# A change to a kernel

A Trainium2 kernel in raw Bass. Each change is traced through the code before it is run; then its result is given, and at the end why.

## The inputs

From the reference program:

~~~python
kernel_name = 'mk_macaron_d1_jaxref_r8_0d8d45'
~~~

The reference program's inputs, by name, type and shape:

~~~text
L0_attn_x: float32 [2, 1024, 128]
L0_attn_Wq: float32 [128, 128]
L0_attn_Wk: float32 [128, 128]
L0_attn_Wv: float32 [128, 128]
L0_ffn_Wqkv: float32 [6, 128, 3072]
L0_ffn_q_scale: float32 [6, 64]
L0_ffn_k_scale: float32 [6, 64]
L0_ffn_Wo: float32 [6, 1024, 128]
L0_ffn_ln_g: float32 [6, 128]
L0_ffn_ln_b: float32 [6, 128]
L0_ffn_W1: float32 [6, 128, 682]
L0_ffn_b1: float32 [6, 682]
L0_ffn_W2: float32 [6, 341, 128]
L0_ffn_b2: float32 [6, 128]
~~~

## The kernel

This version passes the check below. Parts that the changes do not touch are left out, as marked.

~~~python
import math
from contextlib import ExitStack
import numpy as np
import concourse.bass as bass
from concourse import mybir
F32 = mybir.dt.float32
BF16 = mybir.dt.bfloat16
I32 = mybir.dt.int32
ALU = mybir.AluOpType
ACT = mybir.ActivationFunctionType
AX = mybir.AxisListType
P = 128
SEQS, SEQ = 2, 1024
TPS = SEQ // P
TILES = SEQS * TPS
LAYERS = 6
HEADS, DH, WIN = 16, 64, 32
INNER = HEADS * DH
GH = 4
GROUPS = HEADS // GH
PAIRS = HEADS // 2
GW = GH * DH
SPAN = WIN + P
UNROLL = 2 * GROUPS
ITERS = TILES // 2
SLOTS = TILES * GROUPS
HID = 341
HCH = [(0, 128), (128, 128), (256, HID - 256)]
CT = 4
CHUNKS = TILES // CT
LAG_T, LAG_S, LAG_EXP, LAG_PT, LAG_AV, LAG_WO = 3, 4, 5, 6, 7, 8
LAG_TAIL = 5
NEG = -1.0e30
MAGIC = 0x5F3759DF
NEWTON = 3
RN_STEPS = 3 + 3 * NEWTON
NORM = 1.0 / math.sqrt(128.0)
def build(nc, x, wq, wk, wv, wqkv, qk_rows, qk_swap_rows, wo, ln_g, ln_b, w1, b1, w2, b2,
          rope_cos, rope_sin, ident, masks, out):
    with ExitStack() as ctx:
        def sb(name, shape, dt=F32):
            return ctx.enter_context(nc.sbuf_tensor(name, shape, dt))
        def ps(name):
            return ctx.enter_context(nc.psum_tensor(name, [P, 512], F32))
        def sem(name):
            return ctx.enter_context(nc.semaphore(name))
        X = sb("X", [P, TILES, P])
        XO = sb("XO", [P, TILES, P])
        XSA = sb("XSA", [P, TILES + 1, P])
        XSF = sb("XSF", [P, TILES + 1, P])
        IDF = sb("IDF", [P, P])
        IDB = sb("IDB", [P, P], BF16)
        MRAW = sb("MRAW", [P, 2, SPAN])
        MASK = sb("MASK", [P, ITERS, 2, SPAN], BF16)
        MASKO = sb("MASKO", [P, 2, SPAN], BF16)
        ROPEC = sb("ROPEC", [P, TPS, P])
        ROPES = sb("ROPES", [P, TPS, P])
        TABC = sb("TABC", [P, TPS, P])
        TABS = sb("TABS", [P, TPS, P])
        QKSC = sb("QKSC", [P, LAYERS, P])
        QKSW = sb("QKSW", [P, LAYERS, P])
        LNG = sb("LNG", [P, LAYERS])
        LNB = sb("LNB", [P, LAYERS])
        B1 = sb("B1", [P, 3, LAYERS, 2])
        B2 = sb("B2", [P, LAYERS, P])
        WQKV = sb("WQKV", [P, GROUPS, 3 * GW])
        WO = sb("WO", [P, PAIRS, P])
        W1 = sb("W1", [P, 2 * HID])
        W2 = sb("W2", [P, 3, P])
        WA = sb("WA", [P, 3, P])
        WAT = sb("WAT", [P, 3, P])
        KEEP = sb("KEEP", [P, ITERS])
        CARRY = sb("CARRY", [P, ITERS, DH])
        LVEC = sb("LVEC", [P, 2])
        BVEC = sb("BVEC", [P, 3, 2])
        B2L = sb("B2L", [P, P])
        XST = sb("XST", [P, 2, P])
        XT = sb("XT", [P, 2, P])
        SQ = sb("SQ", [P, 2, 2 * GW])
        SS = sb("SS", [P, 2, 2 * GH])
        SSC = sb("SSC", [P, 2, 2 * GH])
        HALF = sb("HALF", [P, 2, 2 * GH], I32)
        SEED = sb("SEED", [P, 2, 2 * GH])
        NT = sb("NT", [P, 2 * GH])
        RN = sb("RN", [P, UNROLL, 2 * GH])
        QKC = sb("QKC", [P, 2, 2 * GW])
        QKS = sb("QKS", [P, 2, 2 * GW])
        QKR = sb("QKR", [P, 4, 2 * GW])
        QT = sb("QT", [P, 2, 2, P])
        KT = sb("KT", [P, PAIRS, WIN + 2 * P])
        V = sb("V", [P, 2, INNER])
        VP = sb("VP", [WIN, 2, INNER])
        MX = sb("MX", [P, 2, GH])
        BIAS = sb("BIAS", [P, 2, GH])
        SUM = sb("SUM", [P, 2, GH])
        RSUM = sb("RSUM", [P, 2, GH])
        PR = sb("PR", [P, 4, GH, SPAN])
        PT = sb("PT", [P, 2, GH, P])
        PTP = sb("PTP", [WIN, 2, GH, WIN])
        OT = sb("OT", [P, 2, 2, P])
        ST = sb("ST", [P, TILES, 6])
        MV = sb("MV", [P, TILES, 2])
        LV = sb("LV", [P, TILES])
        LH = sb("LH", [P, TILES], I32)
        LT = sb("LT", [P, TILES])
        RSTD = sb("RSTD", [P, TILES])
        XN = sb("XN", [P, 2, CT, P])
        XNT = sb("XNT", [P, 2, CT * P])
        GL = sb("GL", [P, 3, CT * P])
        HT = sb("HT", [P, 2, 3, CT * P])
        YB = sb("YB", [P, 2, CT, P])
        GXT = TABC
        GQT = XNT[:, :, :].rearrange("p a b -> p (a b)")
        GKT = YB[:, :, :, :].rearrange("p a b c -> p (a b c)")
        GV = XN[:, :, :, :].rearrange("p a b c -> p (a b) c")
        GX = TABS
        GP = V
        GPT = HT[:, :, :, :].rearrange("p a b c -> p (a b c)")[:, 0:2 * SEQ].rearrange("p (a b) -> p a b", a=2)
        GMX = sb("GMX", [P, 2])
        GSUM = sb("GSUM", [P, 2])
        GRS = sb("GRS", [P, 2])
        QKP, VPS, TPS_, SA, SB_, PTPS, AVP, WOP = [ps(n) for n in ("b_qk", "b_v", "b_t", "b_sa", "b_sb", "b_pt", "b_av", "b_wo")]
        SP2 = [SA, SB_]
        XNP, YP = QKP, WOP
        GATE, LIN = [VPS, TPS_, SA], [SB_, PTPS, AVP]
# ... lines 126 to 129 left out
        wqkv_in = sem("wqkv_in")
        ffw_in = sem("ffw_in")
        lvec_ready = sem("lvec_ready")
        tab_ready = sem("tab_ready")
        qk_done = sem("qk_done"); qkv_done = sem("qkv_done"); rotT_done = sem("rotT_done"); scores_done = sem("scores_done")
        probsT_done = sem("probsT_done"); av_done = sem("av_done"); wo_done = sem("wo_done")
        squared = sem("squared"); v_ready = sem("v_ready"); qkT_ready = sem("qkT_ready")
        exp_done = sem("exp_done"); outT_ready = sem("outT_ready")
        rotprod_done = sem("rotprod_done"); summed = sem("summed"); rn_step = sem("rn_step"); max_done = sem("max_done"); bias_ready = sem("bias_ready")
        recip_done = sem("recip_done"); probs_ready = sem("probs_ready"); prevT_ready = sem("prevT_ready")
        probsT_ready = sem("probsT_ready"); vtail_ready = sem("vtail_ready")
        rot_added = sem("rot_added"); rot_ready = sem("rot_ready")
        xs_staged = sem("xs_staged"); xT_done = sem("xT_done"); xT_ready = sem("xT_ready")
        x_tile = sem("x_tile")
        shift_f = [sem(f"shift_f{i}") for i in range(2)]
        x_chunk = sem("x_chunk"); xn_ready = sem("xn_ready"); xnT_done = sem("xnT_done"); xnT_ready = sem("xnT_ready")
        y_done = sem("y_done"); yb_ready = sem("yb_ready")
        shift_a = [sem(f"shift_a{i}") for i in range(2)]
# ... lines 148 to 157 left out
        N_CONST = 13
        def tile_of(p, j):
            return p * 2 + j // GROUPS
        def slot_loop(e, L, half, slots):
            slots(L, half, e.snap(L * ITERS), 0, True, False)
            with e.Fori(1, ITERS) as p:
                slots(L, half, e.snap(L * ITERS + p), p, False, False)
            slots(L, half, e.snap(L * ITERS + ITERS), ITERS, False, True)
        def active(j, lag, first, last):
            return not (first and j < lag) and not (last and j >= lag)
        @block.sync
        def _(sp):
            sp.dma_start(XO[:, :, :], x.rearrange("b (t p) d -> p (b t) d", p=P)).then_inc(const_in, 16)
            sp.dma_start(IDF[:, :], ident).then_inc(const_in, 16)
            sp.dma_start(MRAW[:, :, :], masks).then_inc(const_in, 16)
            sp.dma_start(ROPEC[:, :, :], rope_cos).then_inc(const_in, 16)
# ... lines 174 to 180 left out
            for k, (lo, n) in enumerate(HCH):
                sp.dma_start(B1[0:n, k, :, :], b1[lo:lo + n]).then_inc(const_in, 16)
            def load_attention_weights(layer):
                src = wqkv[bass.ds(layer, 1), :, :].rearrange("a e n -> (a e) n")
                for part in range(3):
                    sp.dma_start(WQKV[:, :, part * GW:(part + 1) * GW],
                                 src[:, part * INNER:(part + 1) * INNER].rearrange("e (g c) -> e g c", g=GROUPS)).then_inc(wqkv_in, 16)
                sp.dma_start(WO[:, :, :], wo[bass.ds(layer, 1), :, :].rearrange("a (q p) n -> p (a q) n", p=P)).then_inc(wqkv_in, 16)
            def plain_wait():
                sp.wait_ge(const_in, 16 * (N_CONST + 3))
# ... lines 191 to 193 left out
            def shift_chunk(c, seen):
                sp.wait_ge(x_chunk, seen)
                plain_wait()
                t = c * CT
                sp.dma_start(XSA[1:P, t:t + CT, DH:P], X[0:P - 1, t:t + CT, DH:P]).then_inc(shift_a[c % 2], 16)
                n = CT - 1 if (t + CT) % TPS == 0 else CT
                sp.dma_start(XSA[0:1, t + 1:t + 1 + n, DH:P], X[P - 1:P, t:t + n, DH:P]).then_inc(shift_a[c % 2], 16)
            for half in range(2):
                for c in range(CHUNKS):
                    n = half * (LAYERS + 1) * CHUNKS + c
                    shift_chunk(c, n + 1)
                with sp.Fori(0, LAYERS) as l:
                    L = half * LAYERS + l
                    sp.wait_ge(x_chunk, sp.snap((half * (LAYERS + 1) + 1 + l) * CHUNKS))
                    plain_wait()
                    sp.dma_start(W1[:, :], w1[bass.ds(l, 1), :, :].rearrange("a e n -> (a e) n")).then_inc(ffw_in, 16)
                    w2l = w2[bass.ds(l, 1), :, :].rearrange("a h n -> (a h) n")
                    sp.dma_start(W2[:, 0:2, :], w2l[0:2 * P, :].rearrange("(k p) n -> p k n", p=P)).then_inc(ffw_in, 16)
                    sp.dma_start(W2[0:HID - 2 * P, 2, :], w2l[2 * P:HID, :]).then_inc(ffw_in, 16)
                    with sp.Fori(0, ITERS) as p:
                        for jt in range(2):
                            t = p * 2 + jt
                            sp.wait_ge(x_tile, sp.snap(L * TILES + p * 2 + jt + 2))
                            plain_wait()
                            sp.dma_start(XSF[1:P, bass.ds(t, 1), DH:P], X[0:P - 1, bass.ds(t, 1), DH:P]).then_inc(shift_f[jt], 16)
                            last_row = X[P - 1:P, bass.ds(t, 1), DH:P] if jt == 0 else CARRY[P - 1:P, bass.ds(p, 1), :]
                            sp.dma_start(XSF[0:1, bass.ds(t + 1, 1), DH:P], last_row).then_inc(shift_f[jt], 16)
                    sp.wait_ge(wo_done, sp.snap(L * SLOTS + SLOTS + 1))
                    plain_wait()
# ... lines 223 to 228 left out
            for c in range(2):
                sp.wait_ge(shift_a[c], 16 * CHUNKS * 2 * (LAYERS + 1))
            sp.wait_ge(wqkv_in, 64 * (2 * LAYERS + 1))
            sp.wait_ge(out_done, 16)
        @block.gpsimd
        def _(pool):
            pool.memset(B1[:, :, :, :], 0.0).then_inc(b1_cleared, 1)
            pool.memset(KEEP[:, :], 1.0).then_inc(const_ready, 1)
            pool.memset(XSA[:, :, :], 0.0).then_inc(const_ready, 1)
            pool.memset(XSF[:, :, :], 0.0).then_inc(const_ready, 1)
            pool.memset(KT[:, :, :], 0.0).then_inc(const_ready, 1)
            pool.memset(VP[:, :, :], 0.0).then_inc(const_ready, 1)
            pool.wait_ge(const_ready, 1)
            pool.memset(KEEP[:, TPS // 2 - 1:ITERS:TPS // 2], 0.0).then_inc(const_ready, 1)
            pool.wait_ge(const_in, 16 * (N_CONST + 3))
            pool.wait_ge(const_ready, 6)
            def slots(L, half, U, p, first, last):
                S, T = pool.snap(U * UNROLL), pool.snap(U * 2)
                for j in range(UNROLL):
                    if not last:
                        pool.wait_ge(rotprod_done, S + j + 1)
                        if not (first and j < 4):
                            pool.wait_ge(rotT_done, S + (j - 3))
                        pool.tensor_tensor(QKR[:, j % 4, :], QKC[:, j % 2, :], QKS[:, j % 2, :], ALU.add).then_inc(rot_added, 1)
                    if active(j, LAG_EXP, first, last):
                        s = j - LAG_EXP
                        pool.wait_ge(recip_done, S + (s + 1))
                        pr = PR[:, s % 4, :, :]
                        pool.tensor_tensor(pr, pr, RSUM[:, s % 2, :].unsqueeze(2).to_broadcast([P, GH, SPAN]), ALU.mult).then_inc(probs_ready, 1)
                    if active(j, 1, first, last):
                        s = j - 1
                        pool.wait_ge(rn_step, pool.snap(S * RN_STEPS + (s + 1) * RN_STEPS))
                        pool.wait_ge(rot_added, S + (s + 1))
                        kk = QKR[:, s % 4, GW:].rearrange("p (h d) -> p h d", h=GH)
                        pool.tensor_tensor(kk, kk, RN[:, s % UNROLL, GH:].unsqueeze(2).to_broadcast([P, GH, DH]), ALU.mult).then_inc(rot_ready, 1)
            for half in range(2):
                with pool.Fori(0, LAYERS) as l:
                    L = half * LAYERS + l
                    if half == 1:
                        pool.wait_ge(outer_done, 2)
                    for tab, rope, sc in ((TABC, ROPEC, QKSC), (TABS, ROPES, QKSW)):
                        pool.tensor_tensor(tab[:, :, :], rope[:, :, :], sc[:, bass.ds(l, 1), :].to_broadcast([P, TPS, P]), ALU.mult).then_inc(tab_ready, 1)
                    slot_loop(pool, L, half, slots)
        @block.tensor
        def _(pe):
# ... lines 274 to 277 left out
            def to_features(L, c):
                pe.wait_ge(xn_ready, pe.snap(L * CHUNKS + (c + 1)))
                if c:
                    pe.wait_ge(xnT_ready, pe.snap(L * CHUNKS + c))
                for i in range(CT):
                    t = nc.tensor.transpose(XNP[:, i * P:(i + 1) * P], XN[:, c % 2, i, :], IDF[:, :])
                t.then_inc(xnT_done, 1)
            def first_tile(count):
                pe.wait_ge(xs_staged, count)
                nc.tensor.transpose(VPS[:, 256:384], XST[:, 0, :], IDF[:, :]).then_inc(xT_done, 1)
            def slots(L, half, U, p, first, last):
                S, T = pe.snap(U * UNROLL), pe.snap(U * 2)
                S2 = pe.snap(S * 2)
                XB = pe.snap(T + L + half)
                for j in range(UNROLL):
                    b = j % 2
                    g, par = j % GROUPS, j // GROUPS
                    if not last:
                        if g == 0:
                            pe.wait_ge(xT_ready, XB + par + 1)
                        if not (first and j < 1):
                            pe.wait_ge(rotprod_done, S + j)
                        mm(QKP[:, :], XT[:, par, :], WQKV[:, g, 0:2 * GW], start=True, stop=True).then_inc(qk_done, 1)
                        if not (first and j < 1):
                            pe.wait_ge(v_ready, S + j)
                        mm(VPS[:, 0:GW], XT[:, par, :], WQKV[:, g, 2 * GW:], start=True, stop=True).then_inc(qkv_done, 1)
                    if active(j, LAG_AV, first, last):
                        s = j - LAG_AV
                        q, sg, spar = s % 2, s % GROUPS, (s // GROUPS) % 2
                        pe.wait_ge(probsT_ready, S + (s + 1))
                        pe.wait_ge(prevT_ready, S + (s + 1))
                        for i in range(GH):
                            hh, pr = i % 2, i // 2
                            col = sg * GW + i * DH
                            mm(AVP[DH * hh:DH * hh + DH, pr * P:(pr + 1) * P], V[:, spar, col:col + DH], PT[:, q, hh * 2 + pr, :],
# ... lines 313 to 316 left out
                            last_av = mm(AVP[DH * hh:DH * hh + DH, pr * P:pr * P + WIN], VP[0:WIN, spar, col:col + DH], PTP[0:WIN, q, hh * 2 + pr, :],
                                         start=False, stop=True, skip_group_check=True)
                        last_av.then_inc(av_done, 1)
                    if active(j, LAG_PT, first, last):
                        s = j - LAG_PT
                        pe.wait_ge(probs_ready, S + (s + 1))
                        for i in range(GH):
                            last_pt = nc.tensor.transpose(PTPS[:, i * P:(i + 1) * P], PR[:, s % 4, i, WIN:SPAN], IDF[:, :])
                        last_pt.then_inc(probsT_done, 1)
                    if g == GROUPS - 1 and not last:
                        pe.wait_ge(xs_staged, XB + par + 2)
                        pe.wait_ge(v_ready, S + j + 1)
                        nc.tensor.transpose(VPS[:, 256:384], XST[:, 1 - par, :], IDF[:, :]).then_inc(xT_done, 1)
                    if active(j, LAG_T, first, last):
                        s = j - LAG_T
                        pe.wait_ge(rot_ready, S + (s + 1))
# ... lines 333 to 368 left out
            def ffn(L, half):
                C, C3 = pe.snap(L * CHUNKS), pe.snap(L * (3 * CHUNKS))
                pe.wait_ge(ffw_in, pe.snap(L * 48 + 48))
                def up(c):
                    pe.wait_ge(xnT_ready, C + (c + 1))
                    for k, (lo, n) in enumerate(HCH):
                        if c:
                            pe.wait_ge(hT_ready, C3 + (3 * (c - 1) + k + 1))
                        mm(GATE[k][0:n, :], W1[:, HID + lo:HID + lo + n], XNT[:, c % 2, :], start=True, stop=True)
                        mm(LIN[k][0:n, :], W1[:, lo:lo + n], XNT[:, c % 2, :], start=True, stop=True).then_inc(w1_done, 1)
                def down(c):
                    pe.wait_ge(hT_ready, C3 + (3 * c + 3))
                    if c:
                        pe.wait_ge(yb_ready, C + c)
                    for i in range(CT):
                        for k, (lo, n) in enumerate(HCH):
                            y = mm(YP[:, i * P:(i + 1) * P], HT[0:n, c % 2, k, i * P:(i + 1) * P], W2[0:n, k, :],
                                   start=(k == 0), stop=(k == 2))
                    y.then_inc(y_done, 1)
                for c in range(CHUNKS):
                    up(c)
                    if c + 1 < CHUNKS:
                        to_features(L, c + 1)
                    if c:
                        down(c - 1)
                pe.wait_ge(hT_ready, C3 + (3 * CHUNKS - 2))
                first_tile(pe.snap(L * (TILES + 1) + (TILES + 2 + half)))
                down(CHUNKS - 1)
            def global_attention():
# ... lines 398 to 401 left out
                with pe.Fori(0, SEQS) as q:
                    G = pe.snap(q * TPS)
# ... lines 404 to 415 left out
                    def scores(i):
                        for n in range(2):
                            t = mm([[SA, SB_], [QKP, VPS]][i % 2][n][:, :], GQT[:, i * P:(i + 1) * P], GKT[:, n * 512:(n + 1) * 512], start=True, stop=True)
                        t.then_inc(g_s, 1)
# ... lines 420 to 438 left out
            for half in range(2):
# ... lines 440 to 442 left out
                first_tile(half * (LAYERS * (TILES + 1) + 1) + 1)
                with pe.Fori(0, LAYERS) as l:
                    L = half * LAYERS + l
                    pe.wait_ge(wqkv_in, pe.snap(L * 64 + 64))
                    slot_loop(pe, L, half, slots)
                    ffn(L, half)
        @block.scalar
        def _(act):
            A = nc.scalar.activation
            act.wait_ge(const_ready, 6)
            def first_tile(count):
                act.wait_ge(xT_done, count)
                A(XT[:, 0, :], VPS[:, 256:384], ACT.Copy).then_inc(xT_ready, 1)
            def slots(L, half, U, p, first, last):
                S, T = act.snap(U * UNROLL), act.snap(U * 2)
                S2 = act.snap(S * 2)
                XB = act.snap(T + L + half)
                for j in range(UNROLL):
                    b = j % 2
                    g, par = j % GROUPS, j // GROUPS
                    if not last:
                        act.wait_ge(qk_done, S + j + 1)
                        if not (first and j < 2):
                            act.wait_ge(summed, S + (j - 1))
                        A(SQ[:, b, :], QKP[:, :], ACT.Square).then_inc(squared, 1)
                        act.wait_ge(qkv_done, S + j + 1)
                        if not (first and j < UNROLL):
                            act.wait_ge(av_done, S + (j - UNROLL + 1))
                            act.wait_ge(vtail_ready, S + (j - UNROLL + 1))
                        A(V[:, par, g * GW:(g + 1) * GW], VPS[:, 0:GW], ACT.Copy).then_inc(v_ready, 1)
                    if active(j, LAG_EXP, first, last):
                        s = j - LAG_EXP
                        act.wait_ge(bias_ready, S + (s + 1))
                        if not (first and s < 2):
                            act.wait_ge(probsT_done, S + (s - 1))
                        if not (first and s < 4):
                            act.wait_ge(prevT_ready, S + (s - 3))
                        for hh in range(2):
                            for pr in range(2):
                                i = 2 * hh + pr
                                e = A(PR[:, s % 4, i, :], SP2[hh][:, pr * SPAN:(pr + 1) * SPAN], ACT.Exp, bias=BIAS[:, s % 2, i:i + 1],
                                      scale=RN[:, s % UNROLL, 2 * pr + hh:2 * pr + hh + 1], accum_out=SUM[:, s % 2, i:i + 1])
                            e.then_inc(exp_done, 1)
                    if active(j, LAG_AV, first, last):
                        s = j - LAG_AV
                        act.wait_ge(av_done, S + (s + 1))
                        if not (first and s < 2):
                            act.wait_ge(wo_done, S + s)
                        A(OT[:, s % 2, :, :], AVP[:, 0:2 * P].rearrange("p (a b) -> p a b", a=2), ACT.Copy).then_inc(outT_ready, 1)
                    if active(j, LAG_PT, first, last):
                        s = j - LAG_PT
                        act.wait_ge(probsT_done, S + (s + 1))
                        if not (first and s < 2):
                            act.wait_ge(av_done, S + (s - 1))
                        A(PT[:, s % 2, :, :], PTPS[:, :].rearrange("p (a b) -> p a b", a=GH), ACT.Copy).then_inc(probsT_ready, 1)
                    if g == GROUPS - 1 and not last:
                        act.wait_ge(xT_done, XB + par + 2)
                        A(XT[:, 1 - par, :], VPS[:, 256:384], ACT.Copy).then_inc(xT_ready, 1)
                    if active(j, LAG_T, first, last):
                        s = j - LAG_T
                        sg, spar = s % GROUPS, (s // GROUPS) % 2
                        act.wait_ge(rotT_done, S + (s + 1))
                        if not (first and s < 2):
                            act.wait_ge(scores_done, S2 + (2 * s - 2))
                        A(QT[:, s % 2, :, :], TPS_[:, 0:2 * P].rearrange("p (a b) -> p a b", a=2), ACT.Copy)
                        kps = TPS_[:, 2 * P:4 * P].rearrange("p (a b) -> p a b", a=2)
                        if spar:
                            A(KT[:, sg * 2:sg * 2 + 2, 0:WIN], kps[:, :, P - WIN:P], ACT.Copy, scale=KEEP[:, bass.ds(p + (s // UNROLL), 1)])
                        A(KT[:, sg * 2:sg * 2 + 2, WIN + spar * P:WIN + (spar + 1) * P], kps, ACT.Copy).then_inc(qkT_ready, 1)
            def ffn(L, half):
                C, C3 = act.snap(L * CHUNKS), act.snap(L * (3 * CHUNKS))
                act.wait_ge(lvec_ready, act.snap(L * 3 + 3))
                for c in range(CHUNKS):
                    act.wait_ge(xnT_done, C + (c + 1))
                    if c >= 2:
                        act.wait_ge(w1_done, C3 + 3 * (c - 1))
                    A(XNT[:, c % 2, :], XNP[:, :], ACT.Identity, scale=LVEC[:, 0:1], bias=LVEC[:, 1:2]).then_inc(xnT_ready, 1)
                    for k, (lo, n) in enumerate(HCH):
                        act.wait_ge(w1_done, C3 + (3 * c + k + 1))
                        if c:
                            act.wait_ge(hT_ready, C3 + (3 * (c - 1) + k + 1))
                        A(GL[0:n, k, :], GATE[k][0:n, :], ACT.Gelu, bias=BVEC[0:n, k, 1:2]).then_inc(gelu_ready, 1)
                first_tile(act.snap(L * (TILES + 1) + (TILES + 2 + half)))
            def global_attention():
                act.wait_ge(waT_done, 1)
                A(WAT[:, :, :], SA[:, 0:3 * P].rearrange("p (a b) -> p a b", a=3), ACT.Copy).then_inc(waT_ready, 1)
                with act.Fori(0, SEQS) as q:
                    G = act.snap(q * TPS)
# ... lines 531 to 551 left out
            for half in range(2):
# ... lines 553 to 555 left out
                with act.Fori(0, LAYERS) as l:
                    L = half * LAYERS + l
# ... lines 558 to 560 left out
        def _(dve):
# ... lines 562 to 573 left out
            def link(ins):
                ins.then_inc(ln_link, 1)
                links[1] += 1
            def linked():
                dve.wait_ge(ln_link, links[0] + links[1])
# ... lines 579 to 613 left out
            def statistics(src, lo=0, hi=TILES):
                for _ in statistics_steps(src, lo, hi):
                    pass
            STAT_LINKS = 5 + 3 * NEWTON
            EARLY = TILES - CT
            def normalize(dst, src, t):
                return dve.tensor_scalar(dst, src, MV[:, t, 0:1], RSTD[:, t:t + 1], ALU.subtract, ALU.mult)
            def enter_stack():
                statistics(XO)
                for c in range(CHUNKS):
                    for t in range(c * CT, (c + 1) * CT):
                        dve.tensor_scalar(XSA[:, t, 0:DH], XO[:, t, 0:DH], MV[:, t, 0:1], RSTD[:, t:t + 1], ALU.subtract, ALU.mult)
                        w = normalize(X[:, t, :], XO[:, t, :], t)
                    w.then_inc(x_chunk, 1)
            def norm_chunk(C, c):
                if c >= 2:
                    dve.wait_ge(xnT_done, C + (c - 1))
                for t in range(c * CT, (c + 1) * CT):
                    n = normalize(XN[:, c % 2, t - c * CT, :], XSF[:, t, :], t)
                n.then_inc(xn_ready, 1)
            def ffn_start(L, l, half):
# ... lines 635 to 644 left out
                C = dve.snap(L * CHUNKS)
# ... lines 646 to 648 left out
            def slots(L, half, U, p, first, last, early=None):
                S, T = dve.snap(U * UNROLL), dve.snap(U * 2)
# ... lines 651 to 653 left out
                def rn_steps(s):
                    b, rn = s % 2, RN[:, s % UNROLL, :]
                    k = s * RN_STEPS
                    def after(n):
                        dve.wait_ge(rn_step, R + (k + n))
# ... lines 659 to 668 left out
                    for it in range(NEWTON):
                        yield
                        after(3 + 3 * it)
                        dve.scalar_tensor_tensor(NT[:, :], rn, -0.5, rn, ALU.mult, ALU.mult).then_inc(rn_step, 1)
                        yield
                        after(4 + 3 * it)
                        dve.tensor_tensor(NT[:, :], NT[:, :], SSC[:, b, :], ALU.mult).then_inc(rn_step, 1)
                        yield
                        after(5 + 3 * it)
                        dve.scalar_tensor_tensor(rn, NT[:, :], 1.5, rn, ALU.add, ALU.mult).then_inc(rn_step, 1)
                def slot(j, step):
                    b = j % 2
                    g, par = j % GROUPS, j // GROUPS
                    step()
                    if not last:
# ... lines 684 to 689 left out
                        HF = DH // 2
                        def tab(t, lo, n):
                            v = t[:, bass.ds(tq + par, 1), :].rearrange("p o (a d) -> p (o a) d", a=2)[:, :, lo:lo + n]
                            return v.unsqueeze(2).to_broadcast([P, 2, GH, n])
# ... lines 694 to 696 left out
                        step()
                        dve.tensor_tensor(qs[:, :, :, HF:DH], raw[:, :, :, 0:HF], tab(TABS, HF, HF), ALU.mult).then_inc(rotprod_done, 1)
                        step()
                    if active(j, LAG_EXP, first, last):
                        s = j - LAG_EXP
                        dve.wait_ge(exp_done, S2 + (2 * s + 2))
                        if not (first and s < 2):
# ... lines 704 to 711 left out
                    if active(j, LAG_S, first, last):
# ... lines 713 to 717 left out
                        dve.wait_ge(max_done, S2 + (2 * s + 2))
                        dve.scalar_tensor_tensor(BIAS[:, s % 2, :].rearrange("p (a b) -> p a b", a=2), MX[:, s % 2, :].rearrange("p (a b) -> p a b", a=2), -1.0,
                                                 RN[:, s % UNROLL, 0:GH].rearrange("p (b a) -> p a b", a=2), ALU.mult, ALU.mult).then_inc(bias_ready, 1)
                    step()
                    if not last:
                        dve.tensor_reduce(SS[:, b, :], SQ[:, b, :].rearrange("p (h d) -> p h d", d=DH), AX.X, ALU.add).then_inc(summed, 1)
                    step()
                    if active(j, LAG_TAIL, first, last):
                        s = j - LAG_TAIL
                        sg, spar = s % GROUPS, (s // GROUPS) % 2
                        dve.wait_ge(v_ready, S + (s + 1))
                        if not first:
                            dve.wait_ge(av_done, S + (s - GROUPS + 2))
                        dve.tensor_copy(VP[0:WIN, 1 - spar, sg * GW:(sg + 1) * GW], V[P - WIN:P, spar, sg * GW:(sg + 1) * GW]).then_inc(vtail_ready, 1)
                    step()
                    if active(j, LAG_WO, first, last) and (j - LAG_WO) % GROUPS == GROUPS - 1:
# ... lines 734 to 738 left out
                        odd = (s // GROUPS) % 2
                        dve.tensor_tensor(XSF[:, bass.ds(tt, 1), 0:DH], o[:, :, 0:DH], xt[:, :, 0:DH], ALU.add).then_inc(half_f, 1)
                        if odd:
                            cp = p + (s // UNROLL)
                            rows = slice(P - WIN, P)
                            dve.tensor_tensor(CARRY[rows, bass.ds(cp, 1), :], o[rows, :, DH:P], X[rows, bass.ds(tt, 1), DH:P], ALU.add).then_inc(carried, 1)
                            dve.wait_ge(carried, dve.snap(U * 2 + ((s // UNROLL) * 2 + 1)))
                            dve.tensor_scalar(CARRY[rows, bass.ds(cp, 1), :], CARRY[rows, bass.ds(cp, 1), :], KEEP[rows, bass.ds(cp, 1)], None, ALU.mult).then_inc(carried, 1)
                        step()
                        dve.wait_ge(half_f, T + (s // GROUPS + 1))
                        dve.tensor_tensor(xt, o, xt, ALU.add).then_inc(x_tile, 1)
                    if g == 1 and not last:
                        if first and par == 0:
                            for c in range(2):
                                dve.wait_ge(shift_a[c], dve.snap((L + half + 1) * (16 * CHUNKS)))
                        if not (first and par == 0):
                            dve.wait_ge(xT_done, dve.snap(T + L + half) + par)
                        dve.tensor_scalar(XST[:, 1 - par:2 - par, :], XSA[:, bass.ds(p * 2 + par + 1, 1), :], 1.0, None, ALU.mult).then_inc(xs_staged, 1)
                    if not (last and j):
                        for _ in range(RN_STEPS):
                            step()
# ... lines 760 to 762 left out
            def ffn(L, l, half):
                C, C3 = dve.snap(L * CHUNKS), dve.snap(L * (3 * CHUNKS))
                def update(c):
                    dve.wait_ge(y_done, C + (c + 1))
                    dve.tensor_tensor(YB[:, c % 2, :, :], YP[:, :].rearrange("p (a b) -> p a b", a=CT), B2L[:, :].unsqueeze(1).to_broadcast([P, CT, P]), ALU.add).then_inc(yb_ready, 1)
                    dve.wait_ge(yb_ready, C + (c + 1))
                    tt = slice(c * CT, (c + 1) * CT)
                    dve.tensor_tensor(XSA[:, tt, 0:DH], YB[:, c % 2, :, 0:DH], X[:, tt, 0:DH], ALU.add).then_inc(half_a, 1)
                    dve.wait_ge(half_a, C + (c + 1))
                    dve.tensor_tensor(X[:, tt, :], YB[:, c % 2, :, :], X[:, tt, :], ALU.add).then_inc(x_chunk, 1)
                for c in range(CHUNKS):
                    if c >= 2:
                        dve.wait_ge(y_done, C + (c - 1))
                    for k, (lo, n) in enumerate(HCH):
                        dve.wait_ge(gelu_ready, C3 + (3 * c + k + 1))
                        dve.scalar_tensor_tensor(HT[0:n, c % 2, k, :], LIN[k][0:n, :], BVEC[0:n, k, 0:1], GL[0:n, k, :], ALU.add, ALU.mult).then_inc(hT_ready, 1)
                    if c == 0:
                        norm_chunk(C, 2)
                        for i in range(2):
                            dve.wait_ge(shift_f[i], dve.snap(L * (32 * ITERS) + 32 * ITERS))
                        statistics(XSF, EARLY, TILES)
                        norm_chunk(C, 3)
                    if c == CHUNKS - 1:
                        dve.wait_ge(shift_a[0], dve.snap((half * (LAYERS + 1) + 1 + l) * (16 * CHUNKS) + 32))
                        stage_first()
                    if c:
                        update(c - 1)
                update(CHUNKS - 1)
            def stage_first():
                dve.tensor_scalar(XST[:, 0, :], XSA[:, 0, :], 1.0, None, ALU.mult).then_inc(xs_staged, 1)
            def leave_stack(n):
                dve.wait_ge(x_chunk, n)
                dve.scalar_tensor_tensor(XO[:, :, :], X[:, :, :], 0.5, XO[:, :, :], ALU.mult, ALU.add).then_inc(outer_done, 1)
            def global_attention():
                with dve.Fori(0, SEQS) as q:
                    G = dve.snap(q * TPS)
# ... lines 799 to 804 left out
                    for n, bank in enumerate((TPS_, PTPS)):
                        dve.tensor_copy(GKT[:, n * 512:(n + 1) * 512], bank[:, :]).then_inc(g_projc, 1)
                    dve.tensor_copy(GV[:, 4:8, :], WOP[:, :].rearrange("p (a b) -> p a b", a=4)).then_inc(g_projc, 1)
                    def finish(i):
                        dve.wait_ge(g_av, G + (i + 1))
                        dve.wait_ge(g_rs, G + (i + 1))
                        xt = XO[:, bass.ds(q * TPS + i, 1), :]
                        dve.scalar_tensor_tensor(xt, AVP[:, 0:P].rearrange("p (a b) -> p a b", a=1), GRS[:, i % 2:i % 2 + 1], xt, ALU.mult, ALU.add).then_inc(g_out, 1)
                    for i in range(TPS):
                        dve.wait_ge(g_s, G + (i + 1))
# ... lines 815 to 822 left out
                        dve.wait_ge(g_link, dve.snap((G + i) * 4 + 2))
                        dve.tensor_scalar(GMX[:, i % 2:i % 2 + 1], GMX[:, i % 2:i % 2 + 1], -1.0, None, ALU.mult).then_inc(g_max, 1)
                        dve.wait_ge(g_exp, G + (i + 1))
                        dve.tensor_tensor(GSUM[:, i % 2:i % 2 + 1], BIAS[:, i % 2, 0:1], BIAS[:, i % 2, 1:2], ALU.add).then_inc(g_link, 1)
                        dve.wait_ge(g_link, dve.snap((G + i) * 4 + 3))
                        dve.reciprocal(GRS[:, i % 2:i % 2 + 1], GSUM[:, i % 2:i % 2 + 1]).then_inc(g_link, 1)
                        dve.wait_ge(g_link, dve.snap((G + i) * 4 + 4))
                        dve.tensor_scalar(GRS[:, i % 2:i % 2 + 1], GRS[:, i % 2:i % 2 + 1], NORM, None, ALU.mult).then_inc(g_rs, 1)
                        dve.wait_ge(g_pt, G + (i + 1))
                        if i >= 2:
# ... lines 833 to 836 left out
            for half in range(2):
                if half == 1:
# ... lines 839 to 841 left out
                    global_attention()
                    dve.wait_ge(g_out, TILES)
                    dve.tensor_copy(LT[:, 0:1], ROPEC[:, 0, 0:1]).then_inc(outer_done, 1)
                    for c in range(2):
                        dve.wait_ge(shift_a[c], (LAYERS + 1) * 16 * CHUNKS)
                    enter_stack()
                for c in range(2):
                    dve.wait_ge(shift_a[c], (half * (LAYERS + 1) + 1) * 16 * CHUNKS)
                stage_first()
                with dve.Fori(0, LAYERS) as l:
                    L = half * LAYERS + l
                    dve.wait_ge(tab_ready, dve.snap(L * 2 + 2))
                    early = ffn_start(L, l, half)
# ... lines 855 to 861 left out
    half = np.arange(0, DH, 2, dtype=f)
# ... lines 863 to 873 left out
def mask_constants():
    i, key = np.arange(P)[:, None], np.arange(SPAN)[None, :] - WIN
    seen = (i >= key) & (i - key <= WIN)
    both = np.stack([seen & (key >= 0), seen], 1)
    return np.where(both, 0.0, NEG).astype(np.float32)
def kernel(**inputs):
# ... lines 880 to 895 left out
    args = [nc.dram_tensor(k, v.shape, F32, kind="ExternalInput").ap() for k, v in arrays.items()]
    out = nc.dram_tensor("y", (SEQS, SEQ, P), F32, kind="ExternalOutput").ap()
# ... lines 898 to 901 left out
~~~

## The check

Each version is built for the chip and then run in the instruction-level simulator with its race detector on. The run must end, and the outputs must be finite and agree with the reference within bounds. A version can fail by a data race, a semaphore race, a deadlock, NaN or inf, wrong values, a read of memory that it has not written, or a refusal by the build. The simulator fills memory that was never written with NaN and refuses most reads of bytes that still belong to an earlier tile.

## Change 1, to the kernel above

~~~diff
--- before.py
+++ after.py
@@ -5,6 +5,7 @@
 from concourse import mybir
 F32 = mybir.dt.float32
 BF16 = mybir.dt.bfloat16
+F32R = mybir.dt.float32r
 I32 = mybir.dt.int32
 ALU = mybir.AluOpType
 ACT = mybir.ActivationFunctionType
@@ -63,7 +64,8 @@
         LNB = sb("LNB", [P, LAYERS])
         B1 = sb("B1", [P, 3, LAYERS, 2])
         B2 = sb("B2", [P, LAYERS, P])
-        WQKV = sb("WQKV", [P, GROUPS, 3 * GW])
+        WQH = sb("WQH", [P, GROUPS, 3 * GW], F32R)
+        WQL = sb("WQL", [P, GROUPS, 3 * GW], F32R)
         WO = sb("WO", [P, PAIRS, P])
         W1 = sb("W1", [P, 2 * HID])
         W2 = sb("W2", [P, 3, P])
@@ -75,7 +77,8 @@
         BVEC = sb("BVEC", [P, 3, 2])
         B2L = sb("B2L", [P, P])
         XST = sb("XST", [P, 2, P])
-        XT = sb("XT", [P, 2, P])
+        XTH = sb("XTH", [P, 2, P], F32R)
+        XTL = sb("XTL", [P, 2, P], F32R)
         SQ = sb("SQ", [P, 2, 2 * GW])
         SS = sb("SS", [P, 2, 2 * GH])
         SSC = sb("SSC", [P, 2, 2 * GH])
@@ -85,6 +88,7 @@
         RN = sb("RN", [P, UNROLL, 2 * GH])
         QKC = sb("QKC", [P, 2, 2 * GW])
         QKS = sb("QKS", [P, 2, 2 * GW])
+        WRAW = [SQ, QKC, QKS]
         QKR = sb("QKR", [P, 4, 2 * GW])
         QT = sb("QT", [P, 2, 2, P])
         KT = sb("KT", [P, PAIRS, WIN + 2 * P])
@@ -130,6 +134,7 @@
         wqkv_in = sem("wqkv_in")
         ffw_in = sem("ffw_in")
         lvec_ready = sem("lvec_ready")
+        wq_high = sem("wq_high"); wq_split = sem("wq_split")
         tab_ready = sem("tab_ready")
         qk_done = sem("qk_done"); qkv_done = sem("qkv_done"); rotT_done = sem("rotT_done"); scores_done = sem("scores_done")
         probsT_done = sem("probsT_done"); av_done = sem("av_done"); wo_done = sem("wo_done")
@@ -139,7 +144,7 @@
         recip_done = sem("recip_done"); probs_ready = sem("probs_ready"); prevT_ready = sem("prevT_ready")
         probsT_ready = sem("probsT_ready"); vtail_ready = sem("vtail_ready")
         rot_added = sem("rot_added"); rot_ready = sem("rot_ready")
-        xs_staged = sem("xs_staged"); xT_done = sem("xT_done"); xT_ready = sem("xT_ready")
+        xs_staged = sem("xs_staged"); xT_done = sem("xT_done"); xT_high = sem("xT_high"); xT_low = sem("xT_low")
         x_tile = sem("x_tile")
         shift_f = [sem(f"shift_f{i}") for i in range(2)]
         x_chunk = sem("x_chunk"); xn_ready = sem("xn_ready"); xnT_done = sem("xnT_done"); xnT_ready = sem("xnT_ready")
@@ -183,8 +188,7 @@
             def load_attention_weights(layer):
                 src = wqkv[bass.ds(layer, 1), :, :].rearrange("a e n -> (a e) n")
                 for part in range(3):
-                    sp.dma_start(WQKV[:, :, part * GW:(part + 1) * GW],
-                                 src[:, part * INNER:(part + 1) * INNER].rearrange("e (g c) -> e g c", g=GROUPS)).then_inc(wqkv_in, 16)
+                    sp.dma_start(WRAW[part][:, :, :].rearrange("p a b -> p (a b)"), src[:, part * INNER:(part + 1) * INNER]).then_inc(wqkv_in, 16)
                 sp.dma_start(WO[:, :, :], wo[bass.ds(layer, 1), :, :].rearrange("a (q p) n -> p (a q) n", p=P)).then_inc(wqkv_in, 16)
             def plain_wait():
                 sp.wait_ge(const_in, 16 * (N_CONST + 3))
@@ -242,6 +246,14 @@
             pool.memset(KEEP[:, TPS // 2 - 1:ITERS:TPS // 2], 0.0).then_inc(const_ready, 1)
             pool.wait_ge(const_in, 16 * (N_CONST + 3))
             pool.wait_ge(const_ready, 6)
+            def split_weights(layers):
+                pool.wait_ge(wqkv_in, pool.snap(layers * 64 + 64))
+                for part, raw in enumerate(WRAW):
+                    raw = raw[:, :, :].rearrange("p a b -> p (a b)").rearrange("p (g c) -> p g c", g=GROUPS)
+                    hi, lo = [w[:, :, part * GW:(part + 1) * GW] for w in (WQH, WQL)]
+                    pool.tensor_tensor(hi, raw, KEEP[:, 0:1].unsqueeze(2).to_broadcast([P, GROUPS, GW]), ALU.mult).then_inc(wq_high, 1)
+                    pool.wait_ge(wq_high, pool.snap(layers * 3 + (part + 1)))
+                    pool.tensor_tensor(lo, raw, hi, ALU.subtract).then_inc(wq_split, 1)
             def slots(L, half, U, p, first, last):
                 S, T = pool.snap(U * UNROLL), pool.snap(U * 2)
                 for j in range(UNROLL):
@@ -266,6 +278,7 @@
                     L = half * LAYERS + l
                     if half == 1:
                         pool.wait_ge(outer_done, 2)
+                    split_weights(L)
                     for tab, rope, sc in ((TABC, ROPEC, QKSC), (TABS, ROPES, QKSW)):
                         pool.tensor_tensor(tab[:, :, :], rope[:, :, :], sc[:, bass.ds(l, 1), :].to_broadcast([P, TPS, P]), ALU.mult).then_inc(tab_ready, 1)
                     slot_loop(pool, L, half, slots)
@@ -282,6 +295,10 @@
                 for i in range(CT):
                     t = nc.tensor.transpose(XNP[:, i * P:(i + 1) * P], XN[:, c % 2, i, :], IDF[:, :])
                 t.then_inc(xnT_done, 1)
+            def by_parts(bank, g, par, lo, hi):
+                mm(bank, XTH[:, par, :], WQH[:, g, lo:hi], start=True, stop=False)
+                mm(bank, XTH[:, par, :], WQL[:, g, lo:hi], start=False, stop=False)
+                return mm(bank, XTL[:, par, :], WQH[:, g, lo:hi], start=False, stop=True)
             def first_tile(count):
                 pe.wait_ge(xs_staged, count)
                 nc.tensor.transpose(VPS[:, 256:384], XST[:, 0, :], IDF[:, :]).then_inc(xT_done, 1)
@@ -294,18 +311,20 @@
                     g, par = j % GROUPS, j // GROUPS
                     if not last:
                         if g == 0:
-                            pe.wait_ge(xT_ready, XB + par + 1)
+                            pe.wait_ge(xT_low, XB + par + 1)
                         if not (first and j < 1):
                             pe.wait_ge(rotprod_done, S + j)
-                        mm(QKP[:, :], XT[:, par, :], WQKV[:, g, 0:2 * GW], start=True, stop=True).then_inc(qk_done, 1)
+                        by_parts(QKP[:, :], g, par, 0, 2 * GW).then_inc(qk_done, 1)
                         if not (first and j < 1):
                             pe.wait_ge(v_ready, S + j)
-                        mm(VPS[:, 0:GW], XT[:, par, :], WQKV[:, g, 2 * GW:], start=True, stop=True).then_inc(qkv_done, 1)
+                        by_parts(VPS[:, 0:GW], g, par, 2 * GW, 3 * GW).then_inc(qkv_done, 1)
                     if active(j, LAG_AV, first, last):
                         s = j - LAG_AV
                         q, sg, spar = s % 2, s % GROUPS, (s // GROUPS) % 2
                         pe.wait_ge(probsT_ready, S + (s + 1))
                         pe.wait_ge(prevT_ready, S + (s + 1))
+                        if g == GROUPS - 1 and not last:
+                            pe.wait_ge(xT_low, XB + par + 2)
                         for i in range(GH):
                             hh, pr = i % 2, i // 2
                             col = sg * GW + i * DH
@@ -317,16 +336,15 @@
                             last_av = mm(AVP[DH * hh:DH * hh + DH, pr * P:pr * P + WIN], VP[0:WIN, spar, col:col + DH], PTP[0:WIN, q, hh * 2 + pr, :],
                                          start=False, stop=True, skip_group_check=True)
                         last_av.then_inc(av_done, 1)
+                    if g == GROUPS - 2 and not last:
+                        pe.wait_ge(xs_staged, XB + par + 2)
+                        nc.tensor.transpose(AVP[:, 256:384], XST[:, 1 - par, :], IDF[:, :]).then_inc(xT_done, 1)
                     if active(j, LAG_PT, first, last):
                         s = j - LAG_PT
                         pe.wait_ge(probs_ready, S + (s + 1))
                         for i in range(GH):
                             last_pt = nc.tensor.transpose(PTPS[:, i * P:(i + 1) * P], PR[:, s % 4, i, WIN:SPAN], IDF[:, :])
                         last_pt.then_inc(probsT_done, 1)
-                    if g == GROUPS - 1 and not last:
-                        pe.wait_ge(xs_staged, XB + par + 2)
-                        pe.wait_ge(v_ready, S + j + 1)
-                        nc.tensor.transpose(VPS[:, 256:384], XST[:, 1 - par, :], IDF[:, :]).then_inc(xT_done, 1)
                     if active(j, LAG_T, first, last):
                         s = j - LAG_T
                         pe.wait_ge(rot_ready, S + (s + 1))
@@ -443,7 +461,7 @@
                 first_tile(half * (LAYERS * (TILES + 1) + 1) + 1)
                 with pe.Fori(0, LAYERS) as l:
                     L = half * LAYERS + l
-                    pe.wait_ge(wqkv_in, pe.snap(L * 64 + 64))
+                    pe.wait_ge(wq_split, pe.snap(L * 3 + 3))
                     slot_loop(pe, L, half, slots)
                     ffn(L, half)
         @block.scalar
@@ -452,7 +470,7 @@
             act.wait_ge(const_ready, 6)
             def first_tile(count):
                 act.wait_ge(xT_done, count)
-                A(XT[:, 0, :], VPS[:, 256:384], ACT.Copy).then_inc(xT_ready, 1)
+                A(XTH[:, 0, :], VPS[:, 256:384], ACT.Copy).then_inc(xT_high, 1)
             def slots(L, half, U, p, first, last):
                 S, T = act.snap(U * UNROLL), act.snap(U * 2)
                 S2 = act.snap(S * 2)
@@ -489,15 +507,15 @@
                         if not (first and s < 2):
                             act.wait_ge(wo_done, S + s)
                         A(OT[:, s % 2, :, :], AVP[:, 0:2 * P].rearrange("p (a b) -> p a b", a=2), ACT.Copy).then_inc(outT_ready, 1)
+                    if g == GROUPS - 2 and not last:
+                        act.wait_ge(xT_done, XB + par + 2)
+                        A(XTH[:, 1 - par, :], AVP[:, 256:384], ACT.Copy).then_inc(xT_high, 1)
                     if active(j, LAG_PT, first, last):
                         s = j - LAG_PT
                         act.wait_ge(probsT_done, S + (s + 1))
                         if not (first and s < 2):
                             act.wait_ge(av_done, S + (s - 1))
                         A(PT[:, s % 2, :, :], PTPS[:, :].rearrange("p (a b) -> p a b", a=GH), ACT.Copy).then_inc(probsT_ready, 1)
-                    if g == GROUPS - 1 and not last:
-                        act.wait_ge(xT_done, XB + par + 2)
-                        A(XT[:, 1 - par, :], VPS[:, 256:384], ACT.Copy).then_inc(xT_ready, 1)
                     if active(j, LAG_T, first, last):
                         s = j - LAG_T
                         sg, spar = s % GROUPS, (s // GROUPS) % 2
@@ -697,6 +715,13 @@
                         step()
                         dve.tensor_tensor(qs[:, :, :, HF:DH], raw[:, :, :, 0:HF], tab(TABS, HF, HF), ALU.mult).then_inc(rotprod_done, 1)
                         step()
+                    if g == 1 and not last:
+                        if first and par == 0:
+                            for c in range(2):
+                                dve.wait_ge(shift_a[c], dve.snap((L + half + 1) * (16 * CHUNKS)))
+                        if not (first and par == 0):
+                            dve.wait_ge(xT_done, dve.snap(T + L + half) + par)
+                        dve.tensor_scalar(XST[:, 1 - par:2 - par, :], XSA[:, bass.ds(p * 2 + par + 1, 1), :], 1.0, None, ALU.mult).then_inc(xs_staged, 1)
                     if active(j, LAG_EXP, first, last):
                         s = j - LAG_EXP
                         dve.wait_ge(exp_done, S2 + (2 * s + 2))
@@ -718,6 +743,9 @@
                         dve.wait_ge(max_done, S2 + (2 * s + 2))
                         dve.scalar_tensor_tensor(BIAS[:, s % 2, :].rearrange("p (a b) -> p a b", a=2), MX[:, s % 2, :].rearrange("p (a b) -> p a b", a=2), -1.0,
                                                  RN[:, s % UNROLL, 0:GH].rearrange("p (b a) -> p a b", a=2), ALU.mult, ALU.mult).then_inc(bias_ready, 1)
+                    if g == GROUPS - 2 and not last:
+                        dve.wait_ge(xT_high, dve.snap(T + L + half) + (par + 2))
+                        dve.tensor_tensor(XTL[:, 1 - par, :], AVP[:, 256:384], XTH[:, 1 - par, :], ALU.subtract).then_inc(xT_low, 1)
                     step()
                     if not last:
                         dve.tensor_reduce(SS[:, b, :], SQ[:, b, :].rearrange("p (h d) -> p h d", d=DH), AX.X, ALU.add).then_inc(summed, 1)
@@ -747,13 +775,6 @@
                         step()
                         dve.wait_ge(half_f, T + (s // GROUPS + 1))
                         dve.tensor_tensor(xt, o, xt, ALU.add).then_inc(x_tile, 1)
-                    if g == 1 and not last:
-                        if first and par == 0:
-                            for c in range(2):
-                                dve.wait_ge(shift_a[c], dve.snap((L + half + 1) * (16 * CHUNKS)))
-                        if not (first and par == 0):
-                            dve.wait_ge(xT_done, dve.snap(T + L + half) + par)
-                        dve.tensor_scalar(XST[:, 1 - par:2 - par, :], XSA[:, bass.ds(p * 2 + par + 1, 1), :], 1.0, None, ALU.mult).then_inc(xs_staged, 1)
                     if not (last and j):
                         for _ in range(RN_STEPS):
                             step()
@@ -787,9 +808,13 @@
                         stage_first()
                     if c:
                         update(c - 1)
+                first_low(dve.snap(L * (TILES + 1) + (TILES + 2 + half)))
                 update(CHUNKS - 1)
             def stage_first():
                 dve.tensor_scalar(XST[:, 0, :], XSA[:, 0, :], 1.0, None, ALU.mult).then_inc(xs_staged, 1)
+            def first_low(count):
+                dve.wait_ge(xT_high, count)
+                dve.tensor_tensor(XTL[:, 0, :], VPS[:, 256:384], XTH[:, 0, :], ALU.subtract).then_inc(xT_low, 1)
             def leave_stack(n):
                 dve.wait_ge(x_chunk, n)
                 dve.scalar_tensor_tensor(XO[:, :, :], X[:, :, :], 0.5, XO[:, :, :], ALU.mult, ALU.add).then_inc(outer_done, 1)
@@ -848,6 +873,7 @@
                 for c in range(2):
                     dve.wait_ge(shift_a[c], (half * (LAYERS + 1) + 1) * 16 * CHUNKS)
                 stage_first()
+                first_low(half * (LAYERS * (TILES + 1) + 1) + 1)
                 with dve.Fori(0, LAYERS) as l:
                     L = half * LAYERS + l
                     dve.wait_ge(tab_ready, dve.snap(L * 2 + 2))
~~~

### Trace

1. Hunks in order.
 - `F32R` is added. `WQKV` becomes `WQH`/`WQL`, and `XT` becomes `XTH`/`XTL`.
 - `WRAW = [SQ, QKC, QKS]` aliases three 4 KiB buffers as the DMA landing area.
 - Semaphores `wq_high`, `wq_split`, `xT_high`, `xT_low` are added and `xT_ready` goes.
 - `load_attention_weights` writes `WRAW`. Pool gains `split_weights(L)` ahead of the tables.
 - PE gains `by_parts` (three matmuls per product), an `xT_low` wait before AV at g == 3, and a transpose into `AVP[:, 256:384]` at g == 2. The old transpose into `VPS` at g == 3 goes, with its `xs_staged` and `v_ready` waits.
 - ACT copies `XTH` from `AVP` at g == 2.
 - DVE stages `XST` earlier in the slot and subtracts `XTL` at g == 2. `first_low` is new.

2. Space. Main terms in bytes per partition: X/XO/XSA/XSF 33792; identities and masks 7808; rope and tables 16384; QKSC/QKSW/LN/B1/B2 9408; WQH/WQL 24576. The running total is 91968. WO to B2L add 14056, giving 106024. XST/XTH/XTL add 3072, SQ to RN 4640, QKC/QKS/QKR 16384, QT/KT/V/VP 27648, giving 157768. MX to OT add 17536, the statistics 768, XN/XNT/GL/HT/YB 30720 and the global smalls 24, giving 206816. The Trainium skill's SBUF page leaves about 208 KiB. The sum is about 6,000 under it, and padding of a few small tensors does not use that up.

3. Raw weights. Each `WRAW` entry flattens to 1024 elements, which matches `INNER`. The view `(g c)` gives [128, 4, 256], matching the slice of `WQH`. Could the DMA for the next layer overwrite `SQ`, `QKC` or `QKS` in use? SP first waits for `wo_done` at `L * SLOTS + SLOTS + 1`. The last WO follows AV, probabilities, scores, `rot_ready` and `rot_added`, so Pool has read QKC/QKS. DVE has reduced SQ, because RN feeds the same chain. The exact position of the load call is in lines left out. In the other direction, PE waits `wq_split >= 3L+3`, and ACT and DVE write these buffers only after `qk_done`. Both directions are ordered.

4. Split arithmetic. `KEEP[:, 0:1]` is 1.0, since the zeroing touches columns 3 and 7 only and `const_ready >= 6` precedes it. `lo` waits for `wq_high` at 1, 2, 3 in layer 0 and 4, 5, 6 in layer 1. All operands are in SBUF, so Pool can access them. The three products hi·hi, hi·lo, lo·hi drop only lo·lo. The flags start/continue/stop form one group on one bank, with nothing between them. The Trainium skill does not say how float32r stores round, but hi+lo keeps the value if they do.

5. Tile counters. With L = 0, half = 0: the first tile gives `xT_low` = 1, and slot 0 waits XB+0+1 = 1. At j = 2 the value becomes 2, and j = 4 waits 2. At j = 6 it becomes 3; trip p = 1 has XB = 2 and waits 3 at j = 0. After 16 stagings the count is 17. `first_low` makes it 18, and layer 1 has XB = 17, waiting 18. The middle trip p = 4 has XB = 8 and waits 9. The counts agree, including `first_low` at `L*17+18+half`.

6. Does `first_low` stall the FFN tail? PE reaches `first_tile` after `down(2)` and `hT_ready >= C3+10`; DVE has issued those and `stage_first`. PE's `down(3)` needs `yb_ready >= C+3`, given by `update(2)` ahead of `first_low`. DVE's `update(3)` comes after it. No cycle. The slot-0 write of VPS waits on `xT_low`, so both readers of `VPS[:, 256:384]` have finished.

7. Does the in-slot wait on `xT_high` cycle? At slot 2, PE needs DVE's slot-1 `rotprod_done` and the `XST` staging of slot 1. ACT needs `bias_ready` from the previous DVE slot and `av_done` from PE. DVE's wait comes after it has supplied these. The printed lines show no cycle.

8. XST staging moved earlier. Its `xT_done` wait XB+par covers the last transpose that read `XST[:, 1-par]`, and the `shift_a` waits travelled with it. `XTH[:, 1-par]` is overwritten after a transpose that follows that half's last matmul in PE program order. The Trainium skill's TensorE page states that matmuls complete in that order, so this is safe.

9. The AVP bank, readers of the new columns. ACT reads `AVP[:, 256:384]`, then DVE reads it after `xT_high`. The next AV write comes at g == 3, behind `pe.wait_ge(xT_low, XB + par + 2)`. In the first trip at j = 3 AV is inactive and nothing is written. At j = 7 the wait is present. This side is closed.

10. The AVP bank, the write itself. Take p = 1, j = 2, s = -5. PE finishes AV with `last_av.then_inc(av_done, 1)`. Its next wait is `pe.wait_ge(xs_staged, XB + par + 2)`, then it writes `AVP[:, 256:384]`. ACT at the same slot waits `av_done >= S + s + 1` and reads `AVP[:, 0:2 * P]` into OT. What makes the transpose wait for that read? `xs_staged` for this tile was given by DVE in slot 1, before this AV, and has no link to this OT copy. `probsT_ready`, which follows OT on ACT, is waited on only before the next AV. `outT_ready` of this slot is not waited on between AV and the transpose; those lines are all printed. Nothing orders the pair.

11. Does it matter when the columns are disjoint? The Trainium skill's PSUM page says two engines on one bank and quadrant collide even at disjoint columns, and asks for guarding by bank. Both accesses cover all four quadrants of `b_av`. The removed code had exactly such a guard: `pe.wait_ge(v_ready, S + j + 1)` held the VPS transpose behind ACT's read of `VPS[:, 0:GW]`. Its counterpart for AVP is absent. With p = 0, j = 2 and j = 6 have inactive AV, so the first exposure is p = 1, j = 2, and it repeats at j = 6.

12. Weighing. Space, counters, weight aliasing and waits hold. The fault found is PE's transpose write into b_av against ACT's OT read of the same bank, unordered in every steady trip. Values would probably remain right in simulation, so a race report should come first. The remaining doubt is whether the detector works at bank granularity for disjoint columns. The forecast is a data race in the second trip of layer 0.

Verdict before the run: it fails with a data race (chance of passing: 20 in 100).

### Result

The version failed with a data race.

~~~text
PsumBankConflict: PSUM bank conflict (core 0): Activation READ(b_av) and the earlier PE WRITE(b_av) both use PSUM bank 6, partitions 0-31, and nothing orders them: the earlier instruction is PE instruction #186 and engine Activation is only synchronized with PE instructions through #185.
Prior Instruction I-1337 :  PE Matmult wait:S[xs_staged]>=R[PE_tmp_1334] out=[dt.float32@b_av_set+256:[[512, 128], [1, 128]]] in=[dt.float32@IDF_set:[[128, 128], [1, 128]], dt.float32@XST_set+128:[[256, 128], [1, 128]]] start_tensor_calc=True stop_tensor_calc=True is_transpose=True tile_size=(128, 128) tile_position=(0, 0)  update:S[xT_done]++1
Current Instruction I-3457 : ACT Activation wait:S[wo_done]>=R[Activation_tmp_3386] out=[dt.float32@OT_set+256:[[512, 128], [1, 256]]] in=[dt.float32@b_av_set:[[512, 128], [1, 256]], 0, 1, 0] func=ActivationFunctionType.Copy  update:S[outT_ready]++1
~~~

## Trying a fix

Step 10 found it: Activation instruction I-3457, the OT copy, reads `b_av`, while PE instruction #186, I-1337, writes `b_av_set+256`. Activation is synchronized only through #185. The transpose needs a wait on `outT_ready`, placed after the probability transposes, because ACT's exponentials in that slot await their `probsT_done`.

~~~diff
--- before.py
+++ after.py
@@ -337,7 +337,4 @@
                                          start=False, stop=True, skip_group_check=True)
                         last_av.then_inc(av_done, 1)
-                    if g == GROUPS - 2 and not last:
-                        pe.wait_ge(xs_staged, XB + par + 2)
-                        nc.tensor.transpose(AVP[:, 256:384], XST[:, 1 - par, :], IDF[:, :]).then_inc(xT_done, 1)
                     if active(j, LAG_PT, first, last):
                         s = j - LAG_PT
@@ -346,4 +343,9 @@
                             last_pt = nc.tensor.transpose(PTPS[:, i * P:(i + 1) * P], PR[:, s % 4, i, WIN:SPAN], IDF[:, :])
                         last_pt.then_inc(probsT_done, 1)
+                    if g == GROUPS - 2 and not last:
+                        pe.wait_ge(xs_staged, XB + par + 2)
+                        if active(j, LAG_AV, first, last):
+                            pe.wait_ge(outT_ready, S + (j - LAG_AV + 1))
+                        nc.tensor.transpose(AVP[:, 256:384], XST[:, 1 - par, :], IDF[:, :]).then_inc(xT_done, 1)
                     if active(j, LAG_T, first, last):
                         s = j - LAG_T
~~~

At p = 1, j = 2, the wait asks for `outT_ready` at 8 + 2 - 8 + 1 = 3, which is that slot's OT copy, so PE no longer writes `b_av` under the read. ACT reaches the copy with the `probsT_done` that PE gives first, so no cycle appears in printed lines. The left-out PE and ACT lines might use `b_av` or `outT_ready` otherwise, and the float32r products have yet to show their values. A pass is likelier than not. Chance of passing: 77 in 100.

The patched version passed the check.

The pass confirms that `outT_ready` orders the transpose behind the OT read, a cure; it was not run on a chip. Two statements are wrong. "8 + 2 - 8 + 1 = 3" should be 8 + 2 - 7 + 1 = 4, as `LAG_AV` is 7. "in that slot await their `probsT_done`" is false: at j = 2 the exponentials ask for 4, which slot 1 gave. The reason given for the move falls with that, the move gives up the transpose's earlier place, and no run tested the wait without the move.

## Why change 1 failed

The deciding rule, in the message and on the Trainium skill's PSUM page, is per bank and quadrant, so disjoint columns do not excuse an unordered pair. Before the change the XT transposes went to VPS, and `pe.wait_ge(v_ready, S + j + 1)` placed the in-slot one after ACT's V copy.

A chip would be harmed if the accesses overlap: the PSUM page reports a collision error and mostly wrong data for colliding readers. No chip run is shown.

The trace in hindsight. Steps 10 and 11 decided the case and hold. The recount agrees on 206816 bytes with about 6,000 to spare, on `xT_low` at 17 then 18, and on s = -5 at p = 1, j = 2. The result settles step 12's doubt whether disjoint columns in one bank are reported. The message does not print the trip, so p = 1 rests on the code.

Step 3 rested partly on the left-out position of the weight load call. The failing version stopped at the conflict, so its values were not shown; the patched version met the bounds. No second fault appeared.

To carry over. When a PE transpose is moved into spare columns of another PSUM bank, check that every other engine's read or write of that bank, in a quadrant the transpose also writes, is ordered with it, even at disjoint columns. See also which wait deleted with the old block kept the old bank's reader apart, and whether the new bank has its counterpart.
